# Start-up order of the first stage: first input loads, first adjacency cast and weight preparation across the SP, ACT and DVE queues

A Trainium2 kernel in raw Bass, reviewed for correctness before it was run.

## The reference

~~~python
import numpy as np
import jax
import jax.numpy as jnp
def _softmax(x, axis=-1):
    return jax.nn.softmax(x, axis=axis)
def _gelu(x):
    return jax.nn.gelu(x, approximate=True)
def _silu(x):
    return jax.nn.silu(x)
def _sigmoid(x):
    return jax.nn.sigmoid(x)
def _layernorm(x, axis=-1, eps=1e-05):
    m = jnp.mean(x, axis=axis, keepdims=True)
    v = jnp.var(x, axis=axis, keepdims=True)
    return (x - m) / jnp.sqrt(v + eps)
def _scatter_add(tgt, idx, src, axis=0):
    return tgt.at[idx].add(src)
def _segment_sum(src, seg, n):
    return jax.ops.segment_sum(src, seg, n)
kernel_name = 'mk_adj_ffn_d1_adj_r2_b9e5c7'
def setup_inputs(seed: int=0):
    np.random.seed(seed)
    _w = jnp.asarray
    def _rec_inputs():
        import jax
        import jax.numpy as jnp
        _gk = jax.random.key(seed)
        x = -0.0002928 + 1 * jax.random.normal(jax.random.fold_in(_gk, 1), (2048, 512), jnp.float32)
        _a = jax.random.bernoulli(jax.random.fold_in(_gk, 2), 0.00390625, (2048, 2048))
        _a = jnp.logical_or(_a, jnp.swapaxes(_a, -1, -2))
        _a = jnp.logical_or(_a, jnp.eye(2048, dtype=bool))
        _af = _a.astype(jnp.float32)
        adj = _af
        return (x, adj)
    x, adj = _rec_inputs()
    def _L0_gnn_setup():
        import jax, jax.numpy as jnp
        import numpy as np
        N = 2048
        D_IN = 512
        H = 16
        DH = D_IN // H
        ALPHA = 0.2
        MASK_VAL = -65500.0
        key = jax.random.key(seed)
        ks = jax.random.split(key, 7)
        x = jax.random.normal(ks[0], (N, D_IN), dtype=jnp.float32)
        adj = jax.random.randint(ks[1], (N, N), 0, 2).astype(jnp.float32)
        s = 1.0 / np.sqrt(D_IN)
        W_seq = jax.random.normal(ks[2], (D_IN, D_IN), dtype=jnp.float32) * s
        a1 = jax.random.normal(ks[3], (DH,), dtype=jnp.float32) / np.sqrt(DH)
        a2 = jax.random.normal(ks[4], (DH,), dtype=jnp.float32) / np.sqrt(DH)
        W_out = jax.random.normal(ks[5], (D_IN, D_IN), dtype=jnp.float32) * s
        b_out = jax.random.normal(ks[6], (D_IN,), dtype=jnp.float32) * 0.01
        return {'x': x, 'adj': adj, 'W_seq': W_seq, 'a1': a1, 'a2': a2, 'W_out': W_out, 'b_out': b_out}
    _L0_gnn_all = _L0_gnn_setup()
    _L0_gnn_in = {k: v for k, v in _L0_gnn_all.items() if k in ('W_seq', 'a1', 'a2', 'W_out', 'b_out')}
    del _L0_gnn_all
    def _L0_ffn_setup():
        import jax, jax.numpy as jnp
        import numpy as np
        key = jax.random.key(seed)
        ks = jax.random.split(key, 6)
        B, S, D, F, E = (4, 1024, 512, 2048, 4)
        sd = 1.0 / np.sqrt(D)
        sf = 1.0 / np.sqrt(F)
        return {'x': jax.random.normal(ks[0], (B, S, D), jnp.float32), 'router_w': jax.random.normal(ks[1], (D, E), jnp.float32) * sd, 'w1': jax.random.normal(ks[2], (E, D, F), jnp.float32) * sd, 'b1': jnp.zeros((E, F), jnp.float32), 'w2': jax.random.normal(ks[3], (E, F, D), jnp.float32) * sf, 'b2': jnp.zeros((E, D), jnp.float32)}
    _L0_ffn_all = _L0_ffn_setup()
    _L0_ffn_in = {k: v for k, v in _L0_ffn_all.items() if k in ('router_w', 'w1', 'b1', 'w2', 'b2')}
    del _L0_ffn_all
    return {'x': x, 'adj': adj, 'L0_gnn_W_seq': _L0_gnn_in['W_seq'], 'L0_gnn_a1': _L0_gnn_in['a1'], 'L0_gnn_a2': _L0_gnn_in['a2'], 'L0_gnn_W_out': _L0_gnn_in['W_out'], 'L0_gnn_b_out': _L0_gnn_in['b_out'], 'L0_ffn_router_w': _L0_ffn_in['router_w'], 'L0_ffn_w1': _L0_ffn_in['w1'], 'L0_ffn_b1': _L0_ffn_in['b1'], 'L0_ffn_w2': _L0_ffn_in['w2'], 'L0_ffn_b2': _L0_ffn_in['b2']}
def reference(x, adj, L0_gnn_W_seq, L0_gnn_a1, L0_gnn_a2, L0_gnn_W_out, L0_gnn_b_out, L0_ffn_router_w, L0_ffn_w1, L0_ffn_b1, L0_ffn_w2, L0_ffn_b2):
    import jax
    import jax.numpy as jnp
    def _L0_gnn_ref(x, adj, W_seq, a1, a2, W_out, b_out):
        import jax, jax.numpy as jnp
        import numpy as np
        N = 2048
        D_IN = 512
        H = 16
        DH = D_IN // H
        ALPHA = 0.2
        MASK_VAL = -65500.0
        seq = (x @ W_seq).reshape(N, H, DH)
        score1 = jnp.einsum('nhd,d->hn', seq, a1)
        score2 = jnp.einsum('nhd,d->hn', seq, a2)
        scores = score1[:, :, None] + score2[:, None, :]
        scores = jax.nn.leaky_relu(scores, negative_slope=ALPHA)
        scores = scores + (1.0 - adj)[None, :, :] * MASK_VAL
        attn = jax.nn.softmax(scores, axis=-1)
        hidden = jnp.einsum('hij,jhd->ihd', attn, seq).reshape(N, D_IN)
        hidden = hidden @ W_out + b_out
        return jax.nn.elu(hidden)
    def _L0_ffn_ref(x, router_w, w1, b1, w2, b2):
        import jax, jax.numpy as jnp
        import numpy as np
        B, S, D = x.shape
        E = w1.shape[0]
        denom = jnp.arange(1, S + 1, dtype=x.dtype)[None, :, None]
        ctx = jnp.cumsum(x, axis=1) / denom
        logits = jnp.einsum('bsd,de->bse', ctx, router_w)
        probs = jax.nn.softmax(logits, axis=-1)
        idx = jnp.argmax(probs, axis=-1)
        gate = jnp.take_along_axis(probs, idx[..., None], axis=-1)
        onehot = jax.nn.one_hot(idx, E, dtype=x.dtype)
        y = jnp.zeros_like(x)
        for e in range(E):
            h = jax.nn.gelu(jnp.einsum('bsd,df->bsf', x, w1[e]) + b1[e])
            y_e = jnp.einsum('bsf,fd->bsd', h, w2[e]) + b2[e]
            y = y + onehot[..., e:e + 1] * y_e
        return gate * y
    x = x + _L0_gnn_ref(_layernorm(x, axis=-1), adj, L0_gnn_W_seq, L0_gnn_a1, L0_gnn_a2, L0_gnn_W_out, L0_gnn_b_out)
    x = x + _L0_ffn_ref(_layernorm(x, axis=-1)[None], L0_ffn_router_w, L0_ffn_w1, L0_ffn_b1, L0_ffn_w2, L0_ffn_b2)[0]
    return x
_drawn_inputs = setup_inputs
def setup_inputs(seed=0):
    import zlib
    import numpy as np
    out = dict(_drawn_inputs(seed))
    spreads = {'L0_ffn_b1': (0.0, 0.471), 'L0_ffn_b2': (0.0, 0.313)}
    factors = {}
    for name, (base, spread) in spreads.items():
        noise = np.random.default_rng([zlib.crc32(name.encode()), seed]).standard_normal(out[name].shape)
        drawn = base * np.exp(spread * noise) if base else spread * noise
        out[name] = jnp.asarray(drawn.astype(out[name].dtype))
    for name, factor in factors.items():
        out[name] = (out[name] * factor).astype(out[name].dtype)
    return out
~~~

## The kernel before

This version passed the check below.

Parts that the change does not touch are left out, as marked.

~~~python
import concourse.bass as bass
from concourse import mybir
from contextlib import ExitStack
def gat_moe_kernel(nc, x, adj, w_seq, a1, a2, w_out, b_out, router_w, w1, b1, w2, b2, out):
    fp32, fp16, bf16, i32 = mybir.dt.float32, mybir.dt.float16, mybir.dt.bfloat16, mybir.dt.int32
    ALU = mybir.AluOpType
    ACT = mybir.ActivationFunctionType
    X = mybir.AxisListType.X
    ds = bass.ds
    P = 128
    N, D = x.shape
    DH = a1.shape[0]
    H = D // DH
    NT = N // P
    KC = D // P
    C = DH + 1
    BD = 2 * C
    Q = 3
    ALPHA = 0.2
    EPS = 1e-5
    SCALE = 256.0
    UNSCALE = 1.0 / (SCALE * SCALE)
    STEEP = 2.0 ** 100
    PAIRS = H // 2
    HALF = NT // 2
    SLOTS = 6
    RING = 4
    G_RING = 8
    COMB_BASE = 1
    BD_STEPS = 8
    LOGITS_AT = 5
    EXP_AT = LOGITS_AT + 9
    ONEHOT_AT = EXP_AT + 7
    ROUTE_STEPS = ONEHOT_AT + 18
    FUSED = (5, 13)
    FUSED_LAST = (3, 8, 13)
    MADE = NT - len(FUSED)
    G_BASE = 2 * NT
    E, F = b1.shape
    FC = F // P
    SLOT = 2 * P
    TT = SLOT // P
    SLOTS_MOE = (N + E * (SLOT - 1)) // SLOT
    CH = 2 * KC
    W = D + 2
    HSCALE = 64.0
    ctx = ExitStack()
    with ctx:
# ... lines 49 to 113 left out
        at[0] = bd_region
        x_in = [sb(f"x_in{b}", [P, D], fp32) for b in range(2)]
        adj_in = [sb(f"adj_in{b}", [P, N], fp32) for b in range(2)]
        adj_b = [sb(f"adj_b{b}", [P, N], bf16) for b in range(2)]
        xs = [sb(f"xs{b}", [P, D], fp32) for b in range(2)]
        x_hl = [sb(f"x_hl{b}", [P, 2, D], fp16) for b in range(2)]
# ... lines 120 to 123 left out
        rstd = [sb(f"rstd{b}", [P, 1], fp32) for b in range(2)]
        degree = [sb(f"degree{b}", [P, 1], fp32) for b in range(2)]
        alone = [sb(f"alone{b}", [P, 1], fp32) for b in range(2)]
        wf = sb("wf", [P, KC, D], fp32)
# ... lines 128 to 211 left out
        psum = ctx.enter_context(nc.psum_tensor("psum", [P, 8, 512], fp32))
# ... lines 213 to 215 left out
        sorted_x = nc.dram_tensor("sorted_x", [SLOTS_MOE * SLOT, W], fp32, kind="Internal").ap()
        x1_dram = nc.dram_tensor("x1_dram", [N, D], fp32, kind="Internal").ap()
        s1_dram = nc.dram_tensor("s1_dram", [H, N], fp32, kind="Internal").ap()
        def sem(name):
            return ctx.enter_context(nc.semaphore(name))
        passed = sem("passed")
        consts, consts0 = sem("consts"), sem("consts0")
        x_loaded = [sem(f"x_loaded{b}") for b in range(2)]
        adj_loaded = [sem(f"adj_loaded{b}") for b in range(2)]
        wq_loaded, wo_loaded, a_loaded, bo_loaded = sem("wq_loaded"), sem("wo_loaded"), sem("a_loaded"), sem("bo_loaded")
        wprod_done = sem("wprod_done")
# ... lines 227 to 230 left out
        hi_done, lo_done, xtr_done, xT_done = (sem(n) for n in ("hi_done", "lo_done", "xtr_done", "xT_done"))
        cast_done, alone_done, amax_done, atr_done, adjT_a, adjT_v = (sem(n) for n in ("cast_done", "alone_done", "amax_done", "atr_done", "adjT_a", "adjT_v"))
        proj_done, s_done, vals_done, s_copied = (sem(n) for n in ("proj_done", "s_done", "vals_done", "s_copied"))
        factors, top_mm, factors_act = sem("factors"), sem("top_mm"), sem("factors_act")
# ... lines 235 to 269 left out
        def chain_apart(eng, s, ins, n):
            ins.then_inc(s, 1)
            wait_apart(eng, s, n)
        x_t = x.rearrange("(t p) d -> p t d", p=P)
        adj_t = adj.rearrange("(t p) n -> p t n", p=P)
        x1_t = x1_dram.rearrange("(t p) d -> p t d", p=P)
        sorted_x_t = sorted_x.rearrange("(s p) d -> p s d", p=P)
        def pipeline(eng, first, steady, ebbing, end, body):
            def turn(i, b, k):
                def tile(lag):
                    if isinstance(i, int):
                        t = i + lag
                        return (t, t % 2, t // 2) if 0 <= t < NT else None
                    return i + lag, (b + lag) % 2, k + (b + lag) // 2
                return tile
            for i in range(first, steady):
                body(i, turn(i, i % 2, i // 2))
            with eng.Fori(steady // 2, ebbing // 2) as k:
                for b in range(2):
                    body(None, turn(2 * k + b, b, k))
            for i in range(ebbing, end):
                body(i, turn(i, i % 2, i // 2))
        FIRST_STAGE = (-2, 4, NT - 2, NT + 1)
        LAST_STAGE = (-1, KC + 2, NT - 2, NT + 5)
        def slot_loop(eng, body):
            body(0, 0, 0, True)
            body(1, 1, 0, True)
            with eng.Fori(1, SLOTS_MOE // 2) as k:
                body(2 * k, 0, k, True)
                body(2 * k + 1, 1, k, True)
            assert SLOTS_MOE % 2
            body(SLOTS_MOE - 1, 0, SLOTS_MOE // 2, False)
        def multiply_weights(eng, i):
            return eng.tensor_tensor(wprod[i].rearrange("p c (h d) -> p (c h) d", d=DH), wf[:, :, :].rearrange("p c (h d) -> p (c h) d", d=DH),
                                     aw[:, i:i + 1, :].to_broadcast([P, KC * H, DH]), ALU.mult)
        def make_bd(eng, made, work, h, slot, n):
            v = vals[:, :, ds(h * DH, DH)]
            fb = fac_b[:, :, ds(h, 1)]
            fd = fac_d[:, :, ds(h, 1)]
            dst = bd[:, ds(slot * (NT * Q * BD), NT * Q * BD)].rearrange("p (t q c) -> p t q c", t=NT, q=Q)
            eng.tensor_tensor(work[:, :, 0:DH], v, fb.to_broadcast([P, NT, DH]), ALU.mult).then_inc(made, 1)
            eng.tensor_tensor(work[:, :, C:C + DH], v, fd.to_broadcast([P, NT, DH]), ALU.mult).then_inc(made, 1)
            eng.tensor_copy(work[:, :, DH:C], fb).then_inc(made, 1)
            chain_apart(eng, made, eng.tensor_copy(work[:, :, C + DH:BD], fd), n + 4)
            chain_apart(eng, made, eng.tensor_copy(dst[:, :, 0, :], work[:, :, :]), n + 5)
            chain_apart(eng, made, eng.tensor_tensor(work[:, :, :], work[:, :, :], dst[:, :, 0, :], ALU.subtract), n + 6)
            chain_apart(eng, made, eng.tensor_copy(dst[:, :, 1, :], work[:, :, :]), n + 7)
            chain_apart(eng, made, eng.tensor_tensor(dst[:, :, 2, :], work[:, :, :], dst[:, :, 1, :], ALU.subtract), n + 8)
        block = ctx.enter_context(nc.Block())
        @block.sync
        def _(sp):
            def load_tile(t, b):
                at_least(sp, xs_done, t - 1)
                sp.dma_start(x_in[b][:, :], x_t[:, ds(t, 1), :]).then_inc(x_loaded[b], 16)
                at_least(sp, cast_done, t - 1)
                sp.dma_start(adj_in[b][:, :], adj_t[:, ds(t, 1), :]).then_inc(adj_loaded[b], 16)
            load_tile(0, 0)
            sp.dma_start(wf[:, :, :], w_seq.rearrange("(c p) n -> p c n", p=P)).then_inc(wq_loaded, 16)
            sp.dma_start(aw[:, 0, :], a1.partition_broadcast(P)).then_inc(a_loaded, 16)
            sp.dma_start(aw[:, 1, :], a2.partition_broadcast(P)).then_inc(a_loaded, 16)
            load_tile(1, 1)
            sp.dma_start(rw[:, :, :], router_w.rearrange("(c p) e -> p c e", p=P)).then_inc(rw_loaded, 16)
            with sp.Fori(1, NT // 2) as k:
                t = 2 * k
                load_tile(t, 0)
                load_tile(t + 1, 1)
            sp.wait_ge(s_copied, 3 * NT)
            sp.dma_start(s1_dram, s_row[0:H, :]).then_inc(s1_stored, 16)
            sp.wait_ge(s1_stored, 16)
            def load_row(h, b):
                at_least(sp, step_ready, 2 * MADE * (h - 1))
                if not isinstance(h, int):
                    sp.wait_ge(g_ready, G_BASE + 2 * NT * (h - 1))
                sp.dma_start(s1row[b][:, :], s1_dram[ds(h, 1), :].partition_broadcast(P)).then_inc(s1_loaded[b], 16)
            sp.wait_ge(factors, 9)
            load_row(0, 0)
            load_row(1, 1)
            with sp.Fori(1, H // 2) as k:
                h = 2 * k
                load_row(h, 0)
                load_row(h + 1, 1)
            sp.wait_ge(g_used, G_RING + 4 * NT * (PAIRS - 1))
            sp.dma_start(wo_f[:, :, :], w_out.rearrange("(c p) n -> p c n", p=P)).then_inc(wo_loaded, 16)
            sp.dma_start(bo_bc[:, :], b_out.partition_broadcast(P)).then_inc(bo_loaded, 16)
            sp.wait_ge(comb_done, COMB_BASE + 2 * H)
            def load_chunk(t, e, c):
                g = CH * t + c
                at_least(sp, w_hi_done, g - 1)
                at_least(sp, w_lo_done, g - 1)
                if c < KC:
                    src = w1[ds(e, 1), c * P:(c + 1) * P, :].rearrange("a p f -> p (a f)")
                    dst = stage[g % 2][:, :]
                else:
                    r = (c - KC) * (F // KC)
                    src = w2[ds(e, 1), r:r + F // KC, :].rearrange("a (q p) d -> p (a q) d", p=P)
                    dst = stage[g % 2][:, :].rearrange("p (q d) -> p q d", d=D)
                sp.dma_start(dst, src).then_inc(stage_loaded[g % 2], 16)
            sp.wait_ge(wlo_done, 3)
            sp.wait_ge(cleared, 16)
            for t in range(2):
                sp.dma_start(px[t][:, :], x_t[:, t, :]).then_inc(px_loaded[t], 16)
            for c in range(3):
                load_chunk(0, 0, c)
            for t in range(2, NT):
                sp.wait_ge(x1_done, t - 1)
                sp.dma_start(px[t % 2][:, :], x_t[:, t, :]).then_inc(px_loaded[t % 2], 16)
                if t + 1 < KC + 2:
                    load_chunk(0, 0, t + 1)
                sp.wait_ge(x1_kept, t - 1)
                sp.dma_start(x1_t[:, t - 2, :], x1[:, t - 2, :]).then_inc(x1_stored, 16)
            for t in range(NT - 2, NT):
                sp.wait_ge(x1_kept, t + 1)
                sp.dma_start(x1_t[:, t, :], x1[:, t, :]).then_inc(x1_stored, 16)
            for c in range(KC + 2, CH):
                load_chunk(0, 0, c)
            sp.wait_ge(b1_loaded, 16)
# ... lines 386 to 399 left out
        def _(pool):
# ... lines 401 to 424 left out
            COMB_STEPS = 4
# ... lines 426 to 444 left out
            def pair(p, prepare):
                if prepare:
                    wait_apart(pool, g_used, G_RING + 4 * NT * p)
                for hh in range(2):
                    for half in range(2):
                        if prepare and hh == 0:
                            h = 2 * p + 4 + half
                            make_bd(pool, bd_chain, bdf, h, h % SLOTS, (h - 2) * BD_STEPS)
                        combine(2 * p + hh, half, half, p % 2, hh, 4 * p + 2 * hh + half)
            with pool.Fori(0, PAIRS - 2) as p:
                pair(p, True)
            with pool.Fori(PAIRS - 2, PAIRS) as p:
                pair(p, False)
            pool.wait_ge(comb_done, COMB_BASE + 2 * H)
            def last_stage(i, tile):
                if tile(1):
                    t, b, k = tile(1)
                    if not isinstance(t, int) or t > 1:
                        wait_apart(pool, h_hi_done, t - 1)
                    wait_apart(pool, rden_done, t + 1)
                    pool.tensor_tensor(hn[b][:, :].rearrange("p (h d) -> p h d", d=DH),
                                       vals[:, ds(t, 1), :].rearrange("p a (h d) -> p (a h) d", d=DH),
                                       rden[b][:, :].rearrange("p (h a) -> p h a", a=1).to_broadcast([P, H, DH]), ALU.mult).then_inc(hn_done, 1)
                if tile(-4):
                    t, b, k = tile(-4)
                    wait_apart(pool, x1_done, t + 1)
                    pool.tensor_copy(x1[:, ds(t, 1), :].rearrange("p a d -> p (a d)"), x1_now[b][:, :]).then_inc(x1_kept, 1)
            pipeline(pool, *LAST_STAGE, last_stage)
            pool.wait_ge(cleared, 16)
            pool.wait_ge(route, ROUTE_STEPS)
            for t in range(NT):
                pool.wait_ge(xn_done, t + 1)
                pool.indirect_dma_start(out=sorted_x, out_offset=bass.IndirectOffsetOnAxis(ap=row_of[:, t:t + 1], axis=0),
                                        in_=xn[:, t, :], in_offset=None).then_inc(scattered, 16)
            pool.wait_ge(scattered, 16 * NT)
            pool.wait_ge(x1_stored, 16 * NT)
            def load_slot(t, b):
                if not isinstance(t, int):
                    wait_apart(pool, xg_lo_done, t - 1)
                else:
                    at_least(pool, xg_lo_done, t - 1)
                pool.dma_start(xg[b][:, :, :], sorted_x_t[:, ds(t * TT, TT), :]).then_inc(xg_loaded[b], 16)
            def slot(t, b, k, ahead):
                if ahead:
                    load_slot(t + 1, 1 - b)
                for tt in range(TT):
                    wait_apart(pool, row_done, TT * t + tt + 1)
                    pool.indirect_dma_start(out=out, out_offset=bass.IndirectOffsetOnAxis(ap=to_token[b][:, tt:tt + 1], axis=0),
                                            in_=y_sb[tt][:, :], in_offset=None).then_inc(out_stored[tt], 16)
                    if tt == 0 and ahead:
                        load_x1(t + 1, 1 - b)
            def load_x1(t, b):
                wait_apart(pool, tokens_known, t + 1)
                for tt in range(TT):
                    pool.indirect_dma_start(out=x1g[b][:, tt, :], out_offset=None, in_=x1_dram,
                                            in_offset=bass.IndirectOffsetOnAxis(ap=from_token[b][:, tt:tt + 1], axis=0)).then_inc(x1g_loaded[b], 16)
            load_slot(0, 0)
            load_x1(0, 0)
            slot_loop(pool, slot)
            for tt in range(TT):
                pool.wait_ge(out_stored[tt], 16 * SLOTS_MOE)
        @block.scalar
        def _(act):
            act.wait_ge(consts0, 2)
            def first_stage(i, tile):
                if i == 0:
                    act.wait_ge(wprep, 4)
                    act.activation(wa_hi[:, :, :], wa[:, :, :], ACT.Copy, scale=SCALE).then_inc(whi_done, 1)
                if tile(1):
                    t, b, k = tile(1)
                    act.wait_ge(mv_done, t + 1)
                    act.activation(std[b][:, :], mv[b][:, 1:2], ACT.Sqrt, bias=eps_col[:, :],
                                   scale=1.0 / (SCALE * SCALE)).then_inc(std_done, 1)
                if tile(0):
                    t, b, k = tile(0)
                    act.wait_ge(atr_done, 2 * t + 1)
                    act.activation(adjT[:, 0:NT // 2, ds(t * P, P)],
                                   bank[4].bitcast(bf16).rearrange("p (j c) -> p j c", c=P), ACT.Copy).then_inc(adjT_a, 1)
                if tile(1):
                    t, b, k = tile(1)
                    act.wait_ge(xs_done, t + 1)
                    at_least(act, xtr_done, t - 1)
                    act.activation(x_hl[b][:, 0, :], xs[b][:, :], ACT.Copy).then_inc(hi_done, 1)
                if i == -1:
                    act.wait_ge(wq_loaded, 16)
                    act.activation(wq_hi[:, :, :], wf[:, :, :], ACT.Copy, scale=SCALE).then_inc(whi_done, 1)
                if tile(2):
                    t, b, k = tile(2)
                    act.wait_ge(adj_loaded[b], 16 * (k + 1))
                    at_least(act, atr_done, 2 * (t - 1))
                    at_least(act, alone_done, t - 1)
                    act.activation(adj_b[b][:, :], adj_in[b][:, :], ACT.Copy, accum_out=degree[b][:, :]).then_inc(cast_done, 1)
                if tile(-1):
                    t, b, k = tile(-1)
                    act.wait_ge(proj_done, t + 1)
                    act.activation(vals[:, ds(t, 1), :], bank[2 + b], ACT.Copy, scale=UNSCALE).then_inc(vals_done, 1)
            pipeline(act, *FIRST_STAGE, first_stage)
            act.wait_ge(factors, 8)
            act.activation(fac_b[:, :, :], sy[:, :, :], ACT.Exp).then_inc(factors_act, 1)
            act.activation(fac_d[:, :, :], sy[:, :, :], ACT.Exp, scale=ALPHA).then_inc(factors_act, 1)
            act.activation(fac_a[:, :, :], sa[:, :, :], ACT.Exp).then_inc(factors_act, 1)
            act.activation(fac_c[:, :, :], sc[:, :, :], ACT.Exp).then_inc(factors_act, 1)
            act.wait_ge(factors_act, 4)
            act.wait_ge(factors, 9)
            def pair(p, fused):
                made = 0
                for hh in range(2):
                    h = 2 * p + hh
                    act.activation(bias_now[hh][:, :], steep_bias[:, :, ds(h, 1)].rearrange("p t a -> p (t a)"), ACT.Copy).then_inc(bias_done, 1)
                    act.wait_ge(bias_done, h + 1)
                    act.wait_ge(s1_loaded[hh], 16 * (p + 1))
                    for half in range(2):
                        w = 2 * hh + half
                        for j in range(NT):
                            if j in fused:
                                continue
                            back = [(ww, jj) for ww in range(-1, w + 1) for jj in range(NT)
                                    if jj not in (fused if ww >= 0 else FUSED) and (ww, jj) < (w, j)][-RING]
                            act.wait_ge(g_ready, G_BASE + 4 * NT * p + back[0] * NT + back[1] + 1)
                            ins = act.activation(steps[made % RING][:, :], s1row[hh][:, half * (N // 2):(half + 1) * (N // 2)],
                                                 ACT.Relu, bias=bias_now[hh][:, j:j + 1], scale=STEEP)
                            ins.then_inc(step_ready, 1)
                            made += 1
            with act.Fori(0, PAIRS - 1) as p:
                pair(p, FUSED)
            pair(PAIRS - 1, FUSED_LAST)
            def chunk_hi(t, b, c, k):
                act.wait_ge(stage_loaded[c % 2], 16 * ((CH // 2) * t + c // 2 + 1))
                if c == 0:
                    at_least(act, down_mm, TT * (t - 1))
                dst = wbuf[b][0][:, c, :] if c < KC else wbuf[b][2][:, (c - KC) * KC:(c - KC + 1) * KC, :].rearrange("p q d -> p (q d)")
                act.activation(dst, stage[c % 2][:, :], ACT.Copy, scale=SCALE).then_inc(w_hi_done, 1)
            act.wait_ge(wo_loaded, 16)
            act.activation(wo_hi[:, :, :], wo_f[:, :, :], ACT.Copy, scale=SCALE).then_inc(whi_done, 1)
            def last_stage(i, tile):
                if i is not None and 2 <= i < KC + 2:
                    chunk_hi(0, 0, i - 2, 0)
                if i is not None and NT + 1 <= i < NT + 3:
                    chunk_hi(0, 0, i - (NT + 1) + KC, 0)
                if tile(-4):
                    t, b, k = tile(-4)
                    act.wait_ge(x1tr_done, t + 1)
                    at_least(act, logit_mm, t - 1)
                    act.activation(x1T[b][:, :, :].rearrange("p c q -> p (c q)"), bank[4 + b], ACT.Copy).then_inc(x1T_done, 1)
                if tile(0):
                    t, b, k = tile(0)
                    act.wait_ge(htr_done, t + 1)
                    at_least(act, out_mm, t - 1)
                    act.activation(hT[b][:, :, :, :].rearrange("p a b c -> p (a b c)"), bank[b].bitcast(fp16), ACT.Copy).then_inc(hT_done, 1)
                if tile(-2):
                    t, b, k = tile(-2)
# ... lines 596 to 601 left out
                if tile(1):
                    t, b, k = tile(1)
                    act.wait_ge(hn_done, t + 1)
                    at_least(act, htr_done, t - 1)
                    act.activation(h_hl[b][:, 0, :], hn[b][:, :], ACT.Copy, scale=SCALE).then_inc(h_hi_done, 1)
            pipeline(act, *LAST_STAGE, last_stage)
            act.wait_ge(mv2_done, NT)
            act.activation(std2[:, :].rearrange("p (t a) -> p t a", a=1), mv2[:, :, 1:2], ACT.Sqrt, bias=eps1[:, :]).then_inc(route_act, 1)
            act.wait_ge(route, EXP_AT)
            act.activation(expd[:, :, :], ctx_l[:, :, :], ACT.Exp).then_inc(route_act, 1)
            for c in range(KC + 2, CH):
                chunk_hi(0, 0, c, 0)
            def tokens_hi(t, b, k):
                act.wait_ge(xg_loaded[b], 16 * (k + 1))
                at_least(act, xgtr_done, TT * t)
                act.activation(xg_hl[:, :, 0, :], xg[b][:, :, 0:D], ACT.Copy, scale=SCALE).then_inc(xg_hi_done, 1)
            def tokens_T(t, b):
                act.wait_ge(xgtr_done, TT * t + 1)
                at_least(act, up_mm, FC * (t - 1))
                act.activation(xgT[b][:, :, :, 0:P].rearrange("p a c q -> p (a c) q"), bank[6].bitcast(fp16).rearrange("p (a q) -> p a q", q=P), ACT.Copy).then_inc(xgT_a, 1)
            def slot(t, b, k, ahead):
                act.wait_ge(bias_loaded[b], 32 * (k + 1))
                for f in range(FC):
                    act.wait_ge(up_mm, FC * t + f + 1)
                    at_least(act, hid_lo, FC * t + f - 3)
                    act.activation(hid[f % 4][:, :], bank[f % 4][:, 0:SLOT], ACT.Gelu_apprx_tanh, bias=b1_now[b][:, f:f + 1], scale=UNSCALE).then_inc(gelu_done, 1)
                    if ahead and f % 4 == 3:
                        chunk_hi(t + 1, 1 - b, f // 4, k)
                if ahead:
                    tokens_hi(t + 1, 1 - b, k + b)
                    for c in range(KC, CH - 1):
                        chunk_hi(t + 1, 1 - b, c, k)
                    tokens_T(t + 1, 1 - b)
                    chunk_hi(t + 1, 1 - b, CH - 1, k)
            tokens_hi(0, 0, 0)
            tokens_T(0, 0)
            slot_loop(act, slot)
        @block.vector
        def _(dve):
            dve.sem_inc(g_ready, G_BASE)
            def weights():
                dve.wait_ge(wq_loaded, 16)
                dve.wait_ge(a_loaded, 32)
                multiply_weights(dve, 0).then_inc(wprep, 1)
                for i in range(2):
                    if i == 0:
                        dve.wait_ge(wprep, 1)
                    else:
                        dve.wait_ge(wprod_done, 1)
                    dve.tensor_reduce(wa[:, :, i * H:(i + 1) * H], wprod[i].rearrange("p c (h d) -> p c h d", d=DH), X, ALU.add).then_inc(wprep, 1)
                dve.wait_ge(consts, 9)
                dve.reciprocal(per_token[:, :], token_no[:, :]).then_inc(wprep, 1)
                dve.wait_ge(whi_done, 1)
                dve.scalar_tensor_tensor(wq_lo[:, :, :].rearrange("p c n -> p (c n)"), wf[:, :, :].rearrange("p c n -> p (c n)"), SCALE, wq_hi[:, :, :].rearrange("p c n -> p (c n)"), ALU.mult, ALU.subtract).then_inc(wlo_done, 1)
            def weights_low():
                dve.wait_ge(whi_done, 2)
                dve.scalar_tensor_tensor(wa_lo[:, :, :], wa[:, :, :], SCALE, wa_hi[:, :, :], ALU.mult, ALU.subtract).then_inc(wlo_done, 1)
            def first_stage(i, tile):
                if i == 0:
                    weights()
                if i == 1:
                    weights_low()
                if tile(1):
                    t, b, k = tile(1)
                    dve.wait_ge(x_loaded[b], 16 * (k + 1))
                    dve.bn_stats(stats[b][:, :], x_in[b][:, :]).then_inc(stats_done, 1)
                    at_least(dve, std_done, t - 1)
                    wait_apart(dve, stats_done, t + 1)
                    dve.bn_aggr(mv[b][:, :], stats[b][:, :]).then_inc(mv_done, 1)
                if tile(0):
                    t, b, k = tile(0)
                    dve.wait_ge(xtr_done, t + 1)
                    at_least(dve, s_done, t - 1)
                    dve.tensor_copy(xT[b][:, :, :, :].rearrange("p a b c -> p (a b c)"), bank[b].bitcast(fp16)).then_inc(xT_done, 1)
                if tile(1):
                    t, b, k = tile(1)
                    dve.wait_ge(std_done, t + 1)
                    dve.reciprocal(rstd[b][:, :], std[b][:, :]).then_inc(rstd_done, 1)
                    dve.wait_ge(rstd_done, t + 1)
                    at_least(dve, hi_done, t - 1)
                    dve.tensor_scalar(xs[b][:, :], x_in[b][:, :], mv[b][:, 0:1], rstd[b][:, :], ALU.subtract, ALU.mult).then_inc(xs_done, 1)
                    dve.wait_ge(cast_done, t + 1)
                    dve.tensor_scalar(alone[b][:, :], degree[b][:, :], 0.5, None, ALU.is_lt).then_inc(alone_done, 1)
                    dve.wait_ge(alone_done, t + 1)
                    dve.tensor_scalar(adj_b[b][:, :], adj_b[b][:, :], alone[b][:, :], None, ALU.max).then_inc(amax_done, 1)
                if tile(1):
                    t, b, k = tile(1)
                    dve.wait_ge(hi_done, t + 1)
                    dve.tensor_tensor(x_hl[b][:, 1, :], xs[b][:, :], x_hl[b][:, 0, :], ALU.subtract).then_inc(lo_done, 1)
                if tile(0):
                    t, b, k = tile(0)
                    dve.wait_ge(atr_done, 2 * t + 2)
                    dve.tensor_copy(adjT[:, NT // 2:NT, ds(t * P, P)], bank[5].bitcast(bf16).rearrange("p (j c) -> p j c", c=P)).then_inc(adjT_v, 1)
                if tile(-1):
                    t, b, k = tile(-1)
                    dve.wait_ge(s_done, t + 1)
                    dve.tensor_scalar(s_tok[:, ds(t, 1), :], bank[6 + b][:, 0:2 * H], UNSCALE, None, ALU.mult).then_inc(s_copied, 1)
                    dve.tensor_scalar(s_row[:, ds(t * P, P)], bank[6 + b][0:2 * H, P:2 * P], UNSCALE, None, ALU.mult).then_inc(s_copied, 1)
                    dve.reduce_max(top_tile[:, ds(t, 1)], bank[6 + b][0:2 * H, P:2 * P], X).then_inc(s_copied, 1)
            pipeline(dve, *FIRST_STAGE, first_stage)
            dve.wait_ge(s_copied, 3 * NT)
            chain(dve, factors, dve.reduce_max(top_row[:, :], top_tile[:, :], X), 1)
            chain(dve, factors, dve.tensor_scalar(top_diag[:, :], identf[0:2 * H, 0:2 * H], top_row[:, :], UNSCALE, ALU.mult, ALU.mult), 2)
            dve.wait_ge(top_mm, 1)
            chain(dve, factors, dve.tensor_copy(top[:, :], bank[0][:, 0:2 * H]), 3)
            top2 = top[:, H:2 * H].rearrange("p (a h) -> p a h", a=1).to_broadcast([P, NT, H])
            chain(dve, factors, dve.tensor_tensor(sx[:, :, :], s_tok[:, :, 0:H], top2, ALU.add), 4)
            dve.tensor_scalar(sa[:, :, :], sx[:, :, :], 1.0 - ALPHA, 0.0, ALU.mult, ALU.min).then_inc(factors, 1)
            dve.tensor_scalar(sc[:, :, :], sx[:, :, :], ALPHA - 1.0, 0.0, ALU.mult, ALU.min).then_inc(factors, 1)
            dve.tensor_tensor(sy[:, :, :], s_tok[:, :, H:2 * H], top2, ALU.subtract).then_inc(factors, 1)
            dve.tensor_scalar(steep_bias[:, :, :], s_tok[:, :, H:2 * H], STEEP, None, ALU.mult).then_inc(factors, 1)
            dve.tensor_scalar(neg_s2[:, :, :], s_tok[:, :, H:2 * H], -1.0, None, ALU.mult).then_inc(factors, 1)
            dve.wait_ge(factors_act, 2)
            dve.wait_ge(vals_done, NT)
            for h in range(2):
                make_bd(dve, bd_first, bdf_first, h, h, h * BD_STEPS)
            def copy_tails(pair, r):
                dst = tsum[:, ds((pair % 2) * (NT * 2 * C), NT * 2 * C)].rearrange("p (t g c) -> p t g c", t=NT, g=2)
                for g in range(2):
                    src = tails[r % 2][:, :, g * Q * C:(g + 1) * Q * C].rearrange("p t (q c) -> p t c q", q=Q)
                    ins = dve.tensor_reduce(dst[:, 4 * r:4 * r + 4, g, :], src, X, ALU.add)
                ins.then_inc(t_free, 1)
            for r in range(4):
                dve.wait_ge(t_done, r + 1)
                copy_tails(0, r)
            def pair(p, ahead, fused):
                made = 0
                for hh in range(2):
                    h = 2 * p + hh
                    dve.wait_ge(s1_loaded[hh], 16 * (p + 1))
                    for half in range(2):
                        w = 4 * p + 2 * hh + half
                        q0 = half * (N // 2)
                        for j in range(NT):
                            dve.wait_ge(g_used, NT * w + j + 1)
                            mask = adjT[:, j, q0:q0 + N // 2]
                            if j in fused:
# ... lines 739 to 744 left out
                            ins.then_inc(g_ready, 1)
                            if j == 5 and ahead:
                                dve.wait_ge(t_done, w + 5)
                                dve.wait_ge(comb_done, COMB_BASE + 4 * p)
# ... lines 749 to 764 left out
            def last_stage(i, tile):
# ... lines 766 to 780 left out
                if tile(-3):
# ... lines 782 to 790 left out
                    dve.bn_stats(stats2[:, ds(t, 1), :].rearrange("p a d -> p (a d)"), x1_now[b][:, :]).then_inc(bn2_done, 1)
                if i is not None and 2 <= i < KC + 2:
                    chunk_lo(0, 0, i - 2)
            dve.wait_ge(whi_done, 3)
# ... lines 795 to 899 left out
            def slot(t, b, k, ahead):
                for f in range(FC):
# ... lines 902 to 907 left out
                    dve.scalar_tensor_tensor(hidT[:, 1, f, :], hid[f % 4][:, :], HSCALE, hidT[:, 0, f, :], ALU.mult, ALU.subtract).then_inc(hid_lo, 1)
                    if ahead and f % 4 == 3:
                        chunk_lo(t + 1, 1 - b, f // 4)
                if ahead:
# ... lines 912 to 923 left out
        def _(pe):
# ... lines 925 to 927 left out
            def first_stage(i, tile):
                if tile(0):
# ... lines 930 to 937 left out
                    for half, copied in enumerate((adjT_a, adjT_v)):
                        at_least(pe, copied, t)
                        dst = bank[4 + half].bitcast(bf16)
                        for n in range(NT // 2):
                            j = half * (NT // 2) + n
                            ins = pe.transpose(dst[:, n * P:(n + 1) * P], adj_b[b][:, j * P:(j + 1) * P], identb[:, :])
                        ins.then_inc(atr_done, 1)
                if tile(-1):
                    t, b, k = tile(-1)
# ... lines 947 to 962 left out
            def all_neighbours(pair, r):
                src = bd[:, ds((pair % 3) * (2 * NT * Q * BD), 2 * NT * Q * BD)].rearrange("p (g t q c) -> p t g q c", g=2, t=NT, q=Q)
                for i in range(4):
                    it = 4 * r + i
                    for j in range(NT):
                        ins = pe.matmul(tails[r % 2][:, i, 0:2 * Q * C], adjT[:, j, it * P:(it + 1) * P], src[:, j, :, :, C:BD],
                                        start=(j == 0 and i % 2 == 0), stop=(j == NT - 1), skip_group_check=True)
                ins.then_inc(t_done, 1)
            pe.wait_ge(bd_first, 2 * BD_STEPS)
# ... lines 972 to 978 left out
            def pair(p, ahead):
                if ahead:
                    pe.wait_ge(bd_chain, BD_STEPS * (2 * p + 2))
                for hh in range(2):
                    src = bd[:, ds((p % 3) * (2 * NT * Q * BD) + hh * (NT * Q * BD), NT * Q * BD)].rearrange("p (t c) -> p t c", t=NT)
                    for half in range(2):
# ... lines 985 to 989 left out
                        for j in range(NT):
                            pe.wait_ge(g_ready, G_BASE + NT * w + j + 1)
                            for i in range(HALF):
                                ins = pe.matmul(sums[:, i, 0:Q * BD], gmask[j % G_RING][:, i * P:(i + 1) * P], src[:, j, :],
                                                start=(j == 0 and i % 2 == 0), stop=(j == NT - 1), skip_group_check=True)
                            ins.then_inc(g_used, 1)
            pair(0, True)
# ... lines 997 to 1047 left out
            def slot(t, b, k, ahead):
# ... lines 1049 to 1059 left out
                for tt in range(TT):
                    if tt == 1 and ahead:
                        token_transposes(t + 1)
                    at_least(pe, y_done, TT * t + tt - 1)
                    for f in range(FC):
                        if tt == 0:
                            pe.wait_ge(hid_lo, FC * t + f + 1)
                        for i, (s, w) in enumerate(((0, w2_hi), (0, w2_lo), (1, w2_hi))):
                            ins = pe.matmul(bank[4 + tt], hidT[:, s, f, tt * P:(tt + 1) * P], w[:, f, :], start=(f == 0 and i == 0), stop=(f == FC - 1 and i == 2))
                    ins.then_inc(down_mm, 1)
            token_transposes(0)
            slot_loop(pe, slot)
_INS = ['x', 'adj', 'L0_gnn_W_seq', 'L0_gnn_a1', 'L0_gnn_a2', 'L0_gnn_W_out', 'L0_gnn_b_out', 'L0_ffn_router_w',
        'L0_ffn_w1', 'L0_ffn_b1', 'L0_ffn_w2', 'L0_ffn_b2']
_OUTS = [((2048 + 256, 512), 'float32')]
def kernel(**inputs):
# ... lines 1076 to 1081 left out
    for name in _INS:
        a = _np.ascontiguousarray(inputs[name])
        arrays[f"in_{name}_dram"] = a
        args.append(nc.dram_tensor(f"in_{name}_dram", a.shape, _mybir.dt.from_np(a.dtype), kind="ExternalInput").ap())
    for i, (shape, dtype) in enumerate(_OUTS):
        dt = _mybir.dt.from_np(_np.dtype(dtype))
        args.append(nc.dram_tensor(f"out_{i}_dram", shape, dt, kind="ExternalOutput").ap())
# ... lines 1089 to 1092 left out
~~~

## The change

The change shortens the start of the first stage. SP issues the first x tile, the sequence weights and the attention vectors ahead of the 1 MiB first adjacency tile, so normalisation and weight preparation need not wait behind it. ACT therefore casts adjacency tile 0 after it has rounded the weights, through a helper `cast_adj` shared with the steady loop. DVE runs `weights()` right after normalising tile 0, in the time it would otherwise spend waiting for that cast.

~~~diff
--- before.py
+++ after.py
@@ -322,12 +322,13 @@
                 at_least(sp, xs_done, t - 1)
                 sp.dma_start(x_in[b][:, :], x_t[:, ds(t, 1), :]).then_inc(x_loaded[b], 16)
                 at_least(sp, cast_done, t - 1)
                 sp.dma_start(adj_in[b][:, :], adj_t[:, ds(t, 1), :]).then_inc(adj_loaded[b], 16)
-            load_tile(0, 0)
+            sp.dma_start(x_in[0][:, :], x_t[:, 0, :]).then_inc(x_loaded[0], 16)
             sp.dma_start(wf[:, :, :], w_seq.rearrange("(c p) n -> p c n", p=P)).then_inc(wq_loaded, 16)
             sp.dma_start(aw[:, 0, :], a1.partition_broadcast(P)).then_inc(a_loaded, 16)
             sp.dma_start(aw[:, 1, :], a2.partition_broadcast(P)).then_inc(a_loaded, 16)
+            sp.dma_start(adj_in[0][:, :], adj_t[:, 0, :]).then_inc(adj_loaded[0], 16)
             load_tile(1, 1)
             sp.dma_start(rw[:, :, :], router_w.rearrange("(c p) e -> p c e", p=P)).then_inc(rw_loaded, 16)
             with sp.Fori(1, NT // 2) as k:
                 t = 2 * k
@@ -505,8 +506,13 @@
                 pool.wait_ge(out_stored[tt], 16 * SLOTS_MOE)
         @block.scalar
         def _(act):
             act.wait_ge(consts0, 2)
+            def cast_adj(t, b, k):
+                act.wait_ge(adj_loaded[b], 16 * (k + 1))
+                at_least(act, atr_done, 2 * (t - 1))
+                at_least(act, alone_done, t - 1)
+                act.activation(adj_b[b][:, :], adj_in[b][:, :], ACT.Copy, accum_out=degree[b][:, :]).then_inc(cast_done, 1)
             def first_stage(i, tile):
                 if i == 0:
                     act.wait_ge(wprep, 4)
                     act.activation(wa_hi[:, :, :], wa[:, :, :], ACT.Copy, scale=SCALE).then_inc(whi_done, 1)
@@ -527,14 +533,11 @@
                     act.activation(x_hl[b][:, 0, :], xs[b][:, :], ACT.Copy).then_inc(hi_done, 1)
                 if i == -1:
                     act.wait_ge(wq_loaded, 16)
                     act.activation(wq_hi[:, :, :], wf[:, :, :], ACT.Copy, scale=SCALE).then_inc(whi_done, 1)
-                if tile(2):
-                    t, b, k = tile(2)
-                    act.wait_ge(adj_loaded[b], 16 * (k + 1))
-                    at_least(act, atr_done, 2 * (t - 1))
-                    at_least(act, alone_done, t - 1)
-                    act.activation(adj_b[b][:, :], adj_in[b][:, :], ACT.Copy, accum_out=degree[b][:, :]).then_inc(cast_done, 1)
+                    cast_adj(0, 0, 0)
+                if tile(2) and i != -2:
+                    cast_adj(*tile(2))
                 if tile(-1):
                     t, b, k = tile(-1)
                     act.wait_ge(proj_done, t + 1)
                     act.activation(vals[:, ds(t, 1), :], bank[2 + b], ACT.Copy, scale=UNSCALE).then_inc(vals_done, 1)
@@ -656,10 +659,8 @@
             def weights_low():
                 dve.wait_ge(whi_done, 2)
                 dve.scalar_tensor_tensor(wa_lo[:, :, :], wa[:, :, :], SCALE, wa_hi[:, :, :], ALU.mult, ALU.subtract).then_inc(wlo_done, 1)
             def first_stage(i, tile):
-                if i == 0:
-                    weights()
                 if i == 1:
                     weights_low()
                 if tile(1):
                     t, b, k = tile(1)
@@ -679,8 +680,10 @@
                     dve.reciprocal(rstd[b][:, :], std[b][:, :]).then_inc(rstd_done, 1)
                     dve.wait_ge(rstd_done, t + 1)
                     at_least(dve, hi_done, t - 1)
                     dve.tensor_scalar(xs[b][:, :], x_in[b][:, :], mv[b][:, 0:1], rstd[b][:, :], ALU.subtract, ALU.mult).then_inc(xs_done, 1)
+                    if i == -1:
+                        weights()
                     dve.wait_ge(cast_done, t + 1)
                     dve.tensor_scalar(alone[b][:, :], degree[b][:, :], 0.5, None, ALU.is_lt).then_inc(alone_done, 1)
                     dve.wait_ge(alone_done, t + 1)
                     dve.tensor_scalar(adj_b[b][:, :], adj_b[b][:, :], alone[b][:, :], None, ALU.max).then_inc(amax_done, 1)
~~~

## The check

The check is the build for the chip, then a run in the instruction-level simulator with its race detector on. The run must end, and the outputs must be finite and agree with the reference within bounds. The ways it can end:

A. it passes
B. a data race: two accesses to the same memory (SBUF, PSUM or DRAM) that nothing orders, a PSUM bank conflict among them
C. a semaphore race: a wait that different increments can meet, or an increment or clear that is not ordered with a wait and can change what the wait sees
D. deadlock or hang: instructions wait on each other for ever, whether the build finds the cycle, the simulator stops, or the run times out
E. NaN or inf turns up in an output or on the way
F. wrong values: finite, but they differ from the reference by more than the check allows
G. a read of memory that was never written or still holds another tile's data, or an access out of bounds
H. the build refuses the kernel: no space, an operand or instruction that the hardware rules do not allow, or a check of the builder such as low-precision accumulation
I. the chip stops the program with an error

## The review, before the run

**Cross-engine waits at the start (largest risk).** `FIRST_STAGE` is (-2, 4, 14, 17), so turns -2 to 3 are unrolled.

- At i = -2, ACT and DVE now issue nothing.
- At i = -1, DVE runs `bn_stats`, `bn_aggr` (mv_done 1), waits std_done 1, then `reciprocal` and xs (xs_done 1). It then runs `weights()` and only afterwards waits cast_done 1.
- At i = -1, ACT waits mv_done 1, runs Sqrt, waits xs_done 1, writes hi (hi_done 1), waits wq_loaded, writes `wq_hi` (whi_done 1), then casts 0 and 1.

`weights()` needs wq_loaded 16, a_loaded 32, wprod_done 1, consts 9 and whi_done 1. ACT reaches whi_done 1 using only mv_done 1 and xs_done 1, both issued on DVE before `weights()`. ACT reaches cast_done 1 with only adj_loaded[0] in addition. There is no cycle.

At i = 0, ACT's `act.wait_ge(wprep, 4)` is met during DVE's turn -1, earlier than before.

**Pool's part.** wprod_done, and apparently consts, come from Pool lines that are not shown. A deadlock would need Pool to wait for alone_done, amax_done or lo_done of tile 0 before its weight product. Those are the only DVE signals that moved behind `weights()`. A constant set-up followed by one product has no reason to do so. This place deserves the least trust.

**SP loads.** The first x load and `load_tile(1, 1)` carry no effective wait (thresholds 0 or below). All loads that `weights()` needs are issued unconditionally. `x_t[:, 0, :]` is [128, 512] and `adj_t[:, 0, :]` is [128, 2048], matching their destinations. The same integer index is already used for `px`.

**Load counts.** x_loaded[0] and adj_loaded[0] still receive 16 for tile 0. The next increment is tile 2's, issued after xs_done >= 1 and cast_done >= 1. Both follow the consumer's wait for 16, so two DMAs never fill one wait.

**Cast counts.** Tile 0 is cast once, at i = -1. `if tile(2) and i != -2` removes only its old place. Tile 1 follows in the same turn. In the `Fori`, i is None, so the condition holds. `cast_adj(*tile(2))` receives the same t, b, k as before. That is 16 casts in tile order, so every cast_done threshold keeps its meaning. For t = 0 and 1 the `at_least` thresholds are 0 or below.

**adj_b and degree.** ACT writes them, and DVE reads after cast_done t + 1. The in-place max waits alone_done. Reuse at t = 2 still waits atr_done 2 and alone_done 1. Casts 0 and 1 now run back to back but use different buffers. `degree` only decides `is_lt 0.5`, and the adjacency has a full diagonal.

**wprep and whi_done.** DVE makes wprep 1, 2, 3, 4 in order. ACT makes whi_done 1 (wq), 2 (wa), 3 (wo) in order, and `weights_low` still waits for 2 at i = 1. `weights()` is called once, since i == -1 occurs once.

**Same-engine hazards on DVE.** The Trainium skill's VectorE page says program order does not make a read after write safe. The first reduce waits wprep 1. The second reads Pool's product behind wprod_done. The low half of x reads xs behind hi_done, which ACT raises only after xs_done. No wait was lost in the move.

**Memory overlay.** `wprod[i]` is used as an access pattern, so it may be a view of a larger tensor. A new conflict would need a buffer live at DVE turn -1 and dead by turn 0. adj_in already had unordered reloads from SP in the passing version, so sharing it would have raced before. Buffers first written at i >= 0, such as adjT, are now further from `weights()`. ACT's own writes to them come after wprep 4.

**PE and PSUM.** No bank, transpose or matmul changes. `wq_lo` is only ready earlier.

**Numerics.** Every operand and operation is the same.

A 95%, B 1.5%, C 0.5%, D 2%, E 0.2%, F 0.3%, G 0.2%, H 0.2%, I 0.1%.

Forecast: A.

## The result

The version passed the check.

## An earlier try

An earlier version of this change deadlocked:

~~~text
DeadlockException: Deadlock detected!
simulate(): machine quiescent with 52 timeline(s) still parked — deadlock:
  core 0 I-1081: parked on SemWait { wait: SyncWait { sync_type: semaphore, id: 136, ant_name: Some("factors_act"), wait_mode: sem_ge_imm, wait_value: Some(4), wait_reg: None }, receive_overhead_ns: 8 }
  core 0 I-11294: parked on SemWait { wait: SyncWait { sync_type: semaphore, id: 124, ant_name: Some("cast_done"), wait_mode: sem_ge_reg, wait_value: None, wait_reg: Some("SP_tmp_238") }, receive_overhead_ns: 0 }
  core 0 I-1986: parked on DeviceAcquire { device: Engine { engine: Activation, component: WAIT_STAGE }, role: OTHER, parts: DeviceParts { mask: 65535, mode: 0 } }
  core 0 I-1986: parked on SemWait { wait: SyncWait { sync_type: semaphore, id: 105, ant_name: Some("adj_loaded0"), wait_mode: sem_ge_imm, wait_value: Some(16), wait_reg: None }, receive_overhead_ns: 8 }
  core 0 I-1988: parked on DeviceAcquire { device: Engine { engine: Activation, component: WAIT_STAGE }, role: OTHER, parts: DeviceParts { mask: 65535, mode: 0 } }
[cut]
~~~

From that version to this one:

~~~diff
--- before.py
+++ after.py
@@ -321,18 +321,20 @@
             def load_tile(t, b):
                 at_least(sp, xs_done, t - 1)
                 sp.dma_start(x_in[b][:, :], x_t[:, ds(t, 1), :]).then_inc(x_loaded[b], 16)
                 at_least(sp, cast_done, t - 1)
                 sp.dma_start(adj_in[b][:, :], adj_t[:, ds(t, 1), :]).then_inc(adj_loaded[b], 16)
             sp.dma_start(x_in[0][:, :], x_t[:, 0, :]).then_inc(x_loaded[0], 16)
             sp.dma_start(wf[:, :, :], w_seq.rearrange("(c p) n -> p c n", p=P)).then_inc(wq_loaded, 16)
             sp.dma_start(aw[:, 0, :], a1.partition_broadcast(P)).then_inc(a_loaded, 16)
             sp.dma_start(aw[:, 1, :], a2.partition_broadcast(P)).then_inc(a_loaded, 16)
+            sp.dma_start(adj_in[0][:, :], adj_t[:, 0, :]).then_inc(adj_loaded[0], 16)
+            load_tile(1, 1)
             sp.dma_start(rw[:, :, :], router_w.rearrange("(c p) e -> p c e", p=P)).then_inc(rw_loaded, 16)
             with sp.Fori(1, NT // 2) as k:
                 t = 2 * k
                 load_tile(t, 0)
                 load_tile(t + 1, 1)
             sp.wait_ge(s_copied, 3 * NT)
             sp.dma_start(s1_dram, s_row[0:H, :]).then_inc(s1_stored, 16)
             sp.wait_ge(s1_stored, 16)
             def load_row(h, b):
~~~

## Which parts matter

Each of these was run through the same check:

- the change without its part at lines 326 to 326 (from `load_tile(0, 0)`) of the kernel before: failed with a data race ("RaceCondition: Single-core race (core 0) / WRITE(adj_in0_113) without proper synchronization with prior op WRITE(adj_in0_113) that updates adj_loaded0 to 16, but this WRITE only waited on adj_loaded0 >= 0. Both are SDMA packets (numbered per (queue, engine) ring, over the whole run, in the order their producers registered them): prior is packets on HWDGE queue of SP (qSPDynamicHW) engines 0,1,2,3,4,5,6,7,8,9,10,11,12,13,14,15 (#1 on engine 0); current is packets on HWDGE queue of SP (qSPDynamicHW) engines 0,1,2,3,4,5,6,7,8,9,10,11,12,13,14,15 (#5 on engi")
- the change without its part at lines 531 to 536 (from `if tile(2):`) of the kernel before: passed the check

## Why

**The load of adjacency tile 0 on SP.** `load_tile(0, 0)` issued two loads and is replaced by its two halves. The x half comes first, and `sp.dma_start(adj_in[0][:, :], adj_t[:, 0, :])` comes after the weights and attention vectors. Correctness needs that second half exactly once, before the loop. The earlier try and one leave-out run show both ways of getting this wrong.

- **No load before the loop.** The earlier try lacked the split adjacency load and `load_tile(1, 1)`.
  - ACT, at i = -1, waits `adj_loaded[0]` at 16 inside `cast_adj(0, 0, 0)`, and only the activation after that wait raises `cast_done`.
  - SP, in its first loop trip (t = 2), waits `at_least(sp, cast_done, t - 1)`, which is 1, and only after that wait issues its first load that raises `adj_loaded[0]`.
  - Each wait therefore precedes the increment the other engine needs. The tool shows both parked: "adj_loaded0" with 16, and "cast_done" against a register.
- **Two loads.** With `load_tile(0, 0)` kept beside the added load, `adj_in[0]` is written twice with no wait between. The report names ring entries #1 and #5. SP's order gives the same numbers: x is 0, adjacency 1, wf 2, the two aw loads 3 and 4, and the added load 5.

In this version tile 0 gives `adj_loaded[0]` 16. The next increment is tile 2's, behind `cast_done` 1, and that cast itself waited for the 16.

**The cast on ACT.** The run with the old `if tile(2):` block put back passed. That run casts tile 0 at i = -2, ahead of the square root and `wq_hi`. So the cast's new place is not needed for correctness; either place gives one cast per tile, in tile order. Keeping `cast_adj(0, 0, 0)` while dropping `and i != -2` would cast tile 0 twice, so each `cast_done` wait for 2 or more would be met one cast early (not run).

**`weights()` on DVE.** At i = -1 ACT waits `xs_done` 1, writes the high half of x, then writes `wq_hi` and raises `whi_done` to 1. `weights()` waits `whi_done` 1. DVE calls it after the `tensor_scalar` that raises `xs_done`, so ACT gets through. Placed before that instruction, DVE would wait for `whi_done` while ACT waited for `xs_done`, a deadlock (not run).

After `weights()`, DVE waits `cast_done` 1. ACT's path to it needs `consts0` 2, `mv_done` 1, `xs_done` 1 and the loads, and both DVE signals come earlier in DVE's order. ACT's `act.wait_ge(wprep, 4)` at i = 0 is met by DVE's turn -1.

**Pool.** `weights()` waits `wprod_done` 1. Only tile 0's `alone_done`, `amax_done` and `lo_done` moved behind it on DVE. The pass shows that Pool does not need them first.

**Not settled.** The DVE move was not run without the rest, nor the rest without it. No run above gives a time, so the gain from the new order is not shown.

## On a chip

The Trainium skill's page on DMA bandwidth and descriptors says DMAs from one issuing engine need not complete in order, and that two in flight on one semaphore can meet a wait early. By the code, tile 0's and tile 2's loads on `adj_loaded[0]` are never in flight together, and `a_loaded` is awaited at its full 32, so the waits on these two semaphores do not lean on completion order. Nothing shown gives a chip run or its timing.

## The review in hindsight

The forecast was right. Two steps decided it.

The first traced both engines through i = -1: "ACT reaches whi_done 1 using only mv_done 1 and xs_done 1, both issued on DVE before `weights()`." That rules out a cycle between DVE and ACT through `whi_done`.

The second was the load count: "The next increment is tile 2's, issued after xs_done >= 1 and cast_done >= 1." The earlier try failed exactly because the `cast_done` wait stood before the first increment of `adj_loaded[0]`, and the leave-out race came from a second load of the same tile.

The review gave its least trust to Pool, whose lines are not shown, and its SP load checks were right. The runs show that two variants of the split load break, in two different ways. The review also did not say that the ACT cast could stay at i = -2 without harm, which the second leave-out run shows.

## What to carry to other kernels

When a helper that issues several loads is split to reorder them, count each load: the lost half left the first consumer and the loop's reload guard waiting on each other, and the doubled half was a write race on the same tile. For each load semaphore, find the first increment in the issuing engine's order and check that no wait before it depends on the consumer of that load. When work moves earlier on one engine, list what it waits for and check that the signals the other engines need to supply it are raised before its new place.
